# A change to a kernel

A Trainium2 kernel in raw Bass for eight cores. Each change is traced through the code before it is run; then its result is given, and at the end why.

## The inputs

From the reference program:

~~~python
kernel_name = 'mk_seq_preln_d1_jaxref_1024_676e24'
def setup_inputs(seed: int = 0):
    np.random.seed(seed)
    _w = jnp.asarray
    def _L0_attn_setup():
        import jax, jax.numpy as jnp
        import numpy as np
        key = jax.random.key(seed)
        k1, k2, k3 = jax.random.split(key, 3)
        B, S, D, N = (2, 2048, 1024, 16)
        H = D // N
        x = jax.random.normal(k1, (B, S, D), dtype=jnp.float32)
        W_qkv = jax.random.normal(k2, (N, D, 3 * H), dtype=jnp.float32) / np.sqrt(D).astype(np.float32)
        W_out = jax.random.normal(k3, (N, H, D), dtype=jnp.float32) / np.sqrt(D).astype(np.float32)
        return {'x': x, 'W_qkv': W_qkv, 'W_out': W_out}
    _L0_attn_in = _L0_attn_setup()
    def _L0_ffn_setup():
        import jax, jax.numpy as jnp
        import numpy as np
        B, S, D = (4, 2048, 1024)
        N_EXPERTS, EXPERT_SIZE = (16, 256)
        WIDTH = N_EXPERTS * EXPERT_SIZE
        key = jax.random.key(seed)
        k_x, k_w1, k_w2, k_g = jax.random.split(key, 4)
        x = jax.random.normal(k_x, (B, S, D), dtype=jnp.float32)
        w1 = jax.random.normal(k_w1, (D, WIDTH), dtype=jnp.float32) / np.sqrt(D).astype(np.float32)
        b1 = jnp.zeros((WIDTH,), dtype=jnp.float32)
        w2 = jax.random.normal(k_w2, (WIDTH, D), dtype=jnp.float32) / np.sqrt(WIDTH).astype(np.float32)
        b2 = jnp.zeros((D,), dtype=jnp.float32)
        return {'x': x, 'w1': w1, 'b1': b1, 'w2': w2, 'b2': b2}
    _L0_ffn_in = _L0_ffn_setup()
    _d = {
        "L0_attn_x": _L0_attn_in["x"],
        "L0_attn_W_qkv": _L0_attn_in["W_qkv"],
        "L0_attn_W_out": _L0_attn_in["W_out"],
        "L0_ffn_w1": _L0_ffn_in["w1"],
        "L0_ffn_b1": _L0_ffn_in["b1"],
        "L0_ffn_w2": _L0_ffn_in["w2"],
        "L0_ffn_b2": _L0_ffn_in["b2"],
    }
    _x0 = _d["L0_attn_x"]
    _d["L0_attn_x"] = jax.random.normal(jax.random.fold_in(jax.random.key(seed), 1), (8, 2048, 1024), dtype=_x0.dtype)
    del _x0
    return _d
~~~

## The kernel

This version passes the check below.

~~~python
import numpy as np
from contextlib import ExitStack
import concourse.bass as bass
import concourse.mybir as mybir
from concourse.bass_utils import run_bass_kernel_spmd
F32 = mybir.dt.float32
BF16 = mybir.dt.bfloat16
AF = mybir.ActivationFunctionType
ALU = mybir.AluOpType
AP = bass.AP
S = 2048
D = 1024
NH = 16
HD = 64
NPAIR = NH // 2
TC = 16
DC = 8
W1N = 4096
NWW = 32
TF = 512
NG = S // TF
EPS = 1e-5
NEG = -1e10
STEPS = [(qb, j) for qb in range(4) for j in range(4 * qb + 4)]
NST = len(STEPS)
NSTEP = NPAIR * NST
FILL = [8 if j == 0 else 0 if j == 4 * qb + 3 else 1 for qb, j in STEPS]
def step_cols(n):
    pair, si = divmod(n, NST)
    qb, j = STEPS[si]
    qlo = max(128 * j, 512 * qb)
    return pair, qb, j, qlo, 512 * (qb + 1) - qlo, qlo - 512 * qb
def is_last(n):
    qb, j = STEPS[n % NST]
    return j == 4 * qb + 3
def build_program():
    nc = bass.Bass("TRN2", target_bir_lowering=False)
    x_d = nc.dram_tensor("x", [S, D], F32, kind="ExternalInput")
    wqk_d = nc.dram_tensor("wqk", [NPAIR, 128, DC * 256], F32, kind="ExternalInput")
    wv_d = nc.dram_tensor("wv", [2, 128, DC * 512], F32, kind="ExternalInput")
    wout_d = nc.dram_tensor("wout", [NH, HD, D], F32, kind="ExternalInput")
    w1_d = nc.dram_tensor("w1", [D, W1N], F32, kind="ExternalInput")
    b1_d = nc.dram_tensor("b1", [128, NWW], F32, kind="ExternalInput")
    w2_d = nc.dram_tensor("w2", [W1N, D], F32, kind="ExternalInput")
    b2_d = nc.dram_tensor("b2", [1, D], F32, kind="ExternalInput")
    identf_d = nc.dram_tensor("identf", [128, 128], F32, kind="ExternalInput")
    maskd_d = nc.dram_tensor("maskd", [128, 128], F32, kind="ExternalInput")
    y_d = nc.dram_tensor("y", [S, D], F32, kind="ExternalOutput")
    w1b_d = nc.dram_tensor("w1b", [8, 128, DC * 512], BF16, kind="Internal")
    w2b_d = nc.dram_tensor("w2b", [128, NWW * D], BF16, kind="Internal")
    with ExitStack() as ctx:
        def sb(name, shape, dt):
            return ctx.enter_context(nc.sbuf_tensor(name, shape, dt))
        def sem(name):
            return ctx.enter_context(nc.semaphore(name))
        x_sb = sb("x_sb", [128, TC, D], F32)
        lnf_sb = sb("lnf_sb", [128, DC, S], BF16)
        wstage = sb("wstage", [128, 8, 1024], BF16)
        identb = sb("identb_sb", [128, 128], BF16)
        maskd = sb("maskd_sb", [128, 128], BF16)
        b1c_sb = sb("b1c_sb", [128, NWW], F32)
        ones_sb = sb("ones_sb", [128, 128], BF16)
        with nc.sbuf_tensor("wqk0_sb", [128, DC * 256], BF16) as wqk0_sb:
            pass
        b2_sb = sb("b2_sb", [128, D], F32)
        WBp_sb = sb("WBp_sb", [128, NPAIR, HD], F32)
        with nc.sbuf_tensor("lntm_sb", [128, 4, D], BF16) as lntm_sb:
            pass
        osc_sb = sb("osc_sb", [128, 2, 1024], F32)
        bst_sb = sb("bst_sb", [128, 2, 12], F32)
        bag_sb = sb("bag_sb", [128, 16, 2], F32)
        rsd_sb = sb("rsd_sb", [128, 16, 2], F32)
        cst_sb = sb("cst_sb", [128, 1], F32)
        actx = ExitStack()
        def asb(name, shape, dt):
            return actx.enter_context(nc.sbuf_tensor(name, shape, dt))
        v_all = asb("v_all", [128, TC, NPAIR, 192], BF16)
        qpair = asb("qpair", [128, 2, S], BF16)
        with nc.sbuf_tensor("k0_sb", [128, S], BF16):
            with nc.sbuf_tensor("wout_sb", [128, DC, D], BF16) as wout_sb:
                pass
        kpair = asb("kpair", [128, 2, S], BF16)
        p_sb = asb("p_sb", [128, 3, 1024], BF16)
        rec_sb = asb("rec_sb", [128, 512], F32)
        t_sb = asb("t_sb", [128, TC, 128], BF16)
        actx.close()
        w2hi_sb = sb("w2hi_sb", [128, 16, D], BF16)
        h1_sb = sb("h1_sb", [128, NWW, TF], BF16)
        lnf2_sb = sb("lnf2_sb", [128, 2, DC, TF], BF16)
        with nc.psum_tensor([128, 8, 1024], BF16) as arenab:
            pass
        arena = ctx.enter_context(nc.psum_tensor([128, 8, 512], F32))
        AR = 8 * 512
        def bankap(b, n=512, row0=0, rows=128):
            return AP(arena, row0 * AR + b * 512, [[AR, rows], [1, n]])
        def w2ap(ww, col):
            if ww < 16:
                return AP(lnf_sb, ww * D + col, [[16 * D, 128], [1, 512]])
            return AP(w2hi_sb, (ww - 16) * D + col, [[16 * D, 128], [1, 512]])
        def slotap(s, dims):
            return AP(wstage, s * 1024, [[8 * 1024, 128]] + dims)
        x_in = [sem(f"x_in{c}") for c in range(TC)]
        cst_in, mask_in, b1_in = sem("cst_in"), sem("mask_in"), sem("b1_in")
        wout_in = [sem(f"wout_in{i}") for i in range(4)]
        wv_in = [sem(f"wv_in{i}") for i in range(2)]
        wqk0_in = sem("wqk0_in")
        wqk_in = [sem(f"wqk_in{i}") for i in range(4)]
        w1_cast, w2_cast = sem("w1_cast"), sem("w2_cast")
        w1b_in = [sem(f"w1b_in{i}") for i in range(2)]
        w2b_in = [sem(f"w2b_in{i}") for i in range(4)]
        b2_in, y_out = sem("b2_in"), sem("y_out")
        pe_wb, pe_tp, pe_v, pe_qk = sem("pe_wb"), sem("pe_tp"), sem("pe_v"), sem("pe_qk")
        pe_s, pe_pv = sem("pe_s"), sem("pe_pv")
        pe_f1, pe_f2 = sem("pe_f1"), sem("pe_f2")
        act_rstd, act_lnf, act_v = sem("act_rstd"), sem("act_lnf"), sem("act_v")
        act_p, act_rec = sem("act_p"), sem("act_rec")
        dve_init, dve_wb, dve_st = sem("dve_init"), sem("dve_wb"), sem("dve_st")
        dve_ln, dve_qk = sem("dve_ln"), sem("dve_qk")
        dve_oc, dve_t = sem("dve_oc"), sem("dve_t")
        dve_h1, dve_y = sem("dve_h1"), sem("dve_y")
        pool_b2, pool_ones = sem("pool_b2"), sem("pool_ones")
        def sync(e):
            for c in range(TC):
                e.dma_start(
                    x_sb[:, c, :], AP(x_d, c * 128 * D, [[D, 128], [1, D]])
                ).then_inc(x_in[c], 16)
            e.dma_start(b1c_sb[:, :], b1_d.ap()).then_inc(b1_in, 16)
            def w1_load(n):
                e.dma_start(
                    slotap(4 * (n % 2), [[1, DC * 512]]),
                    AP(w1b_d, (n % 8) * 128 * DC * 512, [[DC * 512, 128], [1, DC * 512]]),
                ).then_inc(w1b_in[n % 2], 16)
            e.wait_ge(w1_cast, 16 * 8)
            for n in range(2):
                e.wait_ge(pe_qk, 56 + 8 * n)
                w1_load(n)
            e.wait_ge(w2_cast, 16 * 8)
            for i in range(4):
                if i == 2:
                    e.wait_ge(pe_pv, NSTEP)
                buf = lnf_sb if i < 2 else w2hi_sb
                e.dma_start(
                    AP(buf, (i % 2) * 8 * D, [[16 * D, 128], [1, 8 * D]]),
                    AP(w2b_d, i * 8 * D, [[NWW * D, 128], [1, 8 * D]]),
                ).then_inc(w2b_in[i], 16)
            for g in range(NG):
                for n in range(8 * g + 2, min(8 * g + 10, 8 * NG)):
                    e.wait_ge(pe_f1, 4 * (n - 2) + 4)
                    w1_load(n)
                for i in range(8 * g, 8 * g + 8):
                    e.wait_ge(dve_y, i + 1)
                    e.dma_start(
                        AP(y_d, (i // 2) * 128 * D + 512 * (i % 2), [[D, 128], [1, 512]]),
                        x_sb[:, i // 2, 512 * (i % 2):512 * (i % 2) + 512],
                    ).then_inc(y_out, 16)
            e.wait_ge(b1_in, 16)
            for c in range(TC):
                e.wait_ge(x_in[c], 16)
            for i in range(4):
                e.wait_ge(w2b_in[i], 16)
            for i in range(2):
                e.wait_ge(w1b_in[i], 16 * 16)
            e.wait_ge(y_out, 16 * 8 * NG)
        def gpsimd(e):
            e.dma_start(identb[:, :], identf_d.ap()).then_inc(cst_in, 16)
            e.dma_start(maskd[:, :], maskd_d.ap()).then_inc(mask_in, 16)
            e.dma_start(
                wqk0_sb[:, :], AP(wqk_d, 0, [[DC * 256, 128], [1, DC * 256]])
            ).then_inc(wqk0_in, 16)
            for h in range(2):
                if h == 1:
                    e.wait_ge(x_in[11], 16)
                e.dma_start(
                    slotap(4 * h, [[1, DC * 512]]),
                    AP(wv_d, h * 128 * DC * 512, [[DC * 512, 128], [1, DC * 512]]),
                ).then_inc(wv_in[h], 16)
            e.wait_ge(x_in[TC - 1], 16)
            for k in range(4):
                e.dma_start(
                    wout_sb[:, 2 * k:2 * k + 2, :],
                    AP(wout_d, k * 256 * D, [[D, 128], [128 * D, 2], [1, D]]),
                ).then_inc(wout_in[k], 16)
            e.memset(
                AP(v_all, 64, [[TC * NPAIR * 192, 128], [192, TC * NPAIR], [1, 64]]), 1.0
            ).then_inc(pool_ones)
            for n in range(1, NPAIR):
                if n <= 4:
                    e.wait_ge(pe_v, TC if n <= 2 else 2 * TC)
                else:
                    e.wait_ge(pe_qk, 8 * (n - 4) + 8)
                e.dma_start(
                    slotap(2 * ((n - 1) % 4), [[1, DC * 256]]),
                    AP(wqk_d, n * 128 * DC * 256, [[DC * 256, 128], [1, DC * 256]]),
                ).then_inc(wqk_in[(n - 1) % 4], 16)
                if n == 4:
                    e.dma_start(b2_sb[:, :], AP(b2_d, 0, [[0, 128], [1, D]])).then_inc(b2_in, 16)
                if n >= 4:
                    for k in range(2 * n - 8, 2 * n - 6):
                        e.dma_start(
                            AP(w1b_d, k * 128 * DC * 512, [[DC * 512, 128], [512, DC], [1, 512]]),
                            AP(w1_d, 512 * k, [[W1N, 128], [128 * W1N, DC], [1, 512]]),
                        ).then_inc(w1_cast, 16)
                        e.dma_start(
                            AP(w2b_d, 4 * k * D, [[NWW * D, 128], [D, 4], [1, D]]),
                            AP(w2_d, 4 * k * 128 * D, [[D, 128], [128 * D, 4], [1, D]]),
                        ).then_inc(w2_cast, 16)
            e.wait_ge(b2_in, 16)
            for c in range(TC):
                e.wait_ge(dve_ln, TC + c + 1)
                e.tensor_add(x_sb[:, c, :], x_sb[:, c, :], b2_sb[:, :]).then_inc(pool_b2)
            e.wait_ge(cst_in, 16)
            e.wait_ge(mask_in, 16)
            e.wait_ge(w1_cast, 16 * 8)
            e.wait_ge(w2_cast, 16 * 8)
            for i in range(4):
                e.wait_ge(wout_in[i], 16)
            e.wait_ge(wqk0_in, 16)
            for i in range(2):
                e.wait_ge(wv_in[i], 16)
            for i in range(4):
                e.wait_ge(wqk_in[i], 32 if i < 3 else 16)
        def tensor(e):
            def transposes(buf, bank):
                for dc in range(DC):
                    mm = e.transpose(
                        AP(arenab, bank * 1024 + dc * 128, [[2 * AR, 128], [1, 128]]),
                        lntm_sb[:, buf, dc * 128:(dc + 1) * 128], identb[:, :])
                mm.then_inc(pe_tp)
            def ln1_transposes(c):
                e.wait_ge(dve_ln, c + 1)
                if c >= 2:
                    e.wait_ge(act_lnf, c - 1)
                transposes(c % 4, c % 2)
            def v_half(u):
                h, c = divmod(u, TC)
                if c == 0:
                    e.wait_ge(wv_in[h], 16)
                if u >= 4:
                    e.wait_ge(act_v, u - 3)
                for dc in range(DC):
                    mm = e.matmul(
                        bankap(2 + u % 4),
                        lnf_sb[:, dc, c * 128:(c + 1) * 128],
                        AP(wstage, 4 * h * 1024 + dc * 512, [[8 * 1024, 128], [1, 512]]),
                        start=(dc == 0), stop=(dc == DC - 1),
                        skip_group_check=True)
                mm.then_inc(pe_v)
            def qk(pair, m):
                ch, dc = divmod(m, DC)
                g, isk, done = ch // 2, ch % 2, 8 * pair + ch
                if pair == 0 and m == 0:
                    e.wait_ge(wqk0_in, 16)
                elif m == 0:
                    e.wait_ge(wqk_in[(pair - 1) % 4], 16 * ((pair - 1) // 4 + 1))
                if pair == 0 and dc == 0:
                    e.wait_ge(act_lnf, 4 * g + 4)
                if dc == 0 and done >= 2:
                    e.wait_ge(dve_qk, done - 1)
                mm = e.matmul(
                    bankap(6 + isk),
                    wqk0_sb[:, dc * 256 + isk * 128:dc * 256 + isk * 128 + 128]
                    if pair == 0 else
                    AP(wstage, ((pair - 1) % 4) * 2048 + dc * 256 + isk * 128,
                       [[8 * 1024, 128], [1, 128]]),
                    lnf_sb[:, dc, g * 512:(g + 1) * 512],
                    start=(dc == 0), stop=(dc == DC - 1), skip_group_check=True)
                if dc == DC - 1:
                    mm.then_inc(pe_qk)
            def score(n):
                pair, qb, j, qlo, w, off = step_cols(n)
                pr, bank = pair % 2, 2 * (n % 2)
                if j == 0:
                    e.wait_ge(dve_qk, 8 * pair + 2 * qb + 2)
                for h in range(2):
                    mm = e.matmul(
                        AP(arena, (bank + h) * 512 + off, [[AR, 128], [1, w]]),
                        kpair[h * 64:(h + 1) * 64, pr, j * 128:(j + 1) * 128],
                        qpair[h * 64:(h + 1) * 64, pr, qlo:qlo + w],
                        start=True, stop=True, skip_group_check=True)
                if qlo == 128 * j:
                    if n == 0:
                        e.wait_ge(mask_in, 16)
                    for h in range(2):
                        mm = e.matmul(
                            AP(arena, (bank + h) * 512 + off, [[AR, 128], [1, 128]]),
                            maskd[:, :], identb[:, :],
                            start=False, stop=True, skip_group_check=True)
                mm.then_inc(pe_s)
            def pv(n):
                pair, qb, j, _, w, off = step_cols(n)
                for h in range(2):
                    mm = e.matmul(
                        AP(arena, (4 + h) * 512 + off, [[AR, 128], [1, w]]),
                        v_all[:, j, pair, 64 * h:64 * h + 128],
                        AP(p_sb, (n % 3) * 1024 + h * 512, [[3 * 1024, 128], [1, w]]),
                        start=(j == 0), stop=(j == 4 * qb + 3), skip_group_check=True)
                mm.then_inc(pe_pv)
            e.wait_ge(cst_in, 16)
            for c in range(4):
                ln1_transposes(c)
            for g in range(4):
                for m in range(16 * g, 16 * g + 16):
                    qk(0, m)
                for t in range(4):
                    v_half(4 * g + t)
                    if g < 3 and t in (1, 2):
                        ln1_transposes(4 * g + 2 * t + 2)
                        ln1_transposes(4 * g + 2 * t + 3)
            e.wait_ge(dve_init, 1)
            for c in range(TC):
                if c == 12:
                    e.wait_ge(act_lnf, TC)
                    for kc in range(DC):
                        if kc % 2 == 0:
                            e.wait_ge(wout_in[kc // 2], 16)
                        for h in range(2):
                            mm = e.matmul(
                                bankap(h), ones_sb[:, 0:128],
                                wout_sb[:, kc, h * 512:(h + 1) * 512],
                                start=(kc == 0), stop=(kc == DC - 1), skip_group_check=True)
                    mm.then_inc(pe_wb)
                if c == TC - 1:
                    e.wait_ge(dve_wb, 1)
                    score(0)
                v_half(TC + c)
            e.wait_ge(act_v, 2 * TC - 2)
            score(1)
            e.wait_ge(act_v, 2 * TC)
            e.wait_ge(pool_ones, 1)
            for n in range(NSTEP):
                pair, qb, j, _, _, _ = step_cols(n)
                m = sum(FILL[:n % NST])
                fill = range(m, m + FILL[n % NST]) if pair + 1 < NPAIR else ()
                e.wait_ge(act_p, n + 1)
                if n + 2 < NSTEP:
                    score(n + 2)
                if j == 0:
                    for m in fill:
                        qk(pair + 1, m)
                    if n > 0:
                        e.wait_ge(dve_oc, 2 * (4 * pair + qb))
                pv(n)
                if j > 0:
                    for m in fill:
                        qk(pair + 1, m)
            e.wait_ge(dve_oc, 8 * NPAIR)
            for t in range(4):
                e.wait_ge(dve_ln, TC + t + 1)
                transposes(t, 4 + t)
            for g in range(NG):
                e.wait_ge(act_lnf, TC + 4 * g + 4)
                for ww in range(NWW):
                    n = NWW * g + ww
                    if ww % 4 == 0:
                        e.wait_ge(w1b_in[(n // 4) % 2], 16 * (n // 8 + 1))
                    if n >= 4:
                        e.wait_ge(dve_h1, n - 3)
                    for dc in range(DC):
                        mm = e.matmul(
                            bankap(ww % 4, TF),
                            AP(wstage, 4 * ((n // 4) % 2) * 1024 + dc * 512 + (ww % 4) * 128,
                               [[8 * 1024, 128], [1, 128]]),
                            lnf2_sb[:, g % 2, dc, :],
                            start=(dc == 0), stop=(dc == DC - 1), skip_group_check=True)
                    mm.then_inc(pe_f1)
                    if g + 1 < NG and ww in (16, 18, 20, 22):
                        t = (ww - 16) // 2
                        e.wait_ge(dve_ln, TC + 4 * (g + 1) + t + 1)
                        if t >= 2:
                            e.wait_ge(act_lnf, TC + 4 * (g + 1) + t - 1)
                        transposes(t, 4 + t % 2)
                for i in range(8 * g, 8 * g + 8):
                    c2, dh = (i // 2) % 4, i % 2
                    if i >= 2:
                        e.wait_ge(dve_y, i - 1)
                    for ww in range(NWW):
                        if i == 0 and ww % 8 == 0:
                            e.wait_ge(w2b_in[ww // 8], 16)
                        if i == 8 * g and ww >= 28:
                            e.wait_ge(dve_h1, NWW * g + ww + 1)
                        mm = e.matmul(
                            bankap(6 + dh), h1_sb[:, ww, 128 * c2:128 * c2 + 128],
                            w2ap(ww, 512 * dh),
                            start=(ww == 0), stop=(ww == NWW - 1), skip_group_check=True)
                    mm.then_inc(pe_f2)
        def scalar(e):
            def rstd(k, i0, n, st):
                e.wait_ge(dve_st, st)
                e.activation(
                    AP(rsd_sb, i0 * 2, [[32, 128], [2, n]]),
                    AP(bag_sb, i0 * 2 + 1, [[32, 128], [2, n]]),
                    AF.Ln, bias=cst_sb[:, 0:1])
                e.drain()
                e.activation(
                    AP(rsd_sb, i0 * 2 + 1, [[32, 128], [2, n]]),
                    AP(rsd_sb, i0 * 2, [[32, 128], [2, n]]),
                    AF.Exp, scale=-0.5).then_inc(act_rstd)
            def lnf_evict(idx, dst, bank):
                e.wait_ge(pe_tp, idx + 1)
                e.activation(
                    dst, AP(arenab, bank * 1024, [[2 * AR, 128], [128, 8], [1, 128]]),
                    AF.Identity).then_inc(act_lnf)
            def ln1_evict(c):
                lnf_evict(c, lnf_sb[:, :, c * 128:c * 128 + 128], c % 2)
            def v_evict(u):
                h, c = divmod(u, TC)
                e.wait_ge(pe_v, u + 1)
                e.activation(
                    AP(v_all, c * NPAIR * 192 + 4 * h * 192,
                       [[TC * NPAIR * 192, 128], [192, 4], [128, 2], [1, HD]]),
                    AP(arena, (2 + u % 4) * 512, [[AR, 128], [128, 4], [64, 2], [1, HD]]),
                    AF.Identity).then_inc(act_v)
            e.wait_ge(dve_init, 2)
            for i in range(2):
                rstd(i, 2 * i, 2, 2 * i + 2)
                ln1_evict(2 * i)
                ln1_evict(2 * i + 1)
            for g in range(4):
                for i in range(2):
                    if g < 3:
                        c = 4 * g + 4 + 2 * i
                        rstd(c // 2, c, 2, c + 2)
                    v_evict(4 * g + 2 * i)
                    if g < 3 and i == 1:
                        ln1_evict(c - 2)
                        ln1_evict(c - 1)
                    v_evict(4 * g + 2 * i + 1)
                if g < 3:
                    ln1_evict(c)
                    ln1_evict(c + 1)
            for c in range(TC):
                v_evict(TC + c)
            def reciprocal(ep):
                e.wait_ge(dve_oc, 2 * ep + 2)
                if ep >= 1:
                    e.wait_ge(dve_t, ep)
                e.activation(rec_sb[0:64, :], osc_sb[64:128, ep % 2, 0:512], AF.Ln)
                e.activation(rec_sb[64:128, :], osc_sb[0:64, ep % 2, 512:1024], AF.Ln)
                e.drain()
                e.activation(rec_sb[:, :], rec_sb[:, :], AF.Exp, scale=-1.0).then_inc(act_rec)
            ep = 0
            for n in range(NSTEP):
                _, _, _, _, w, off = step_cols(n)
                e.wait_ge(pe_s, n + 1)
                if n >= 3:
                    e.wait_ge(pe_pv, n - 2)
                e.activation(
                    AP(p_sb, (n % 3) * 1024, [[3 * 1024, 128], [512, 2], [1, w]]),
                    AP(arena, 2 * (n % 2) * 512 + off, [[AR, 128], [512, 2], [1, w]]),
                    AF.Exp, scale=0.125).then_inc(act_p)
                if n >= 3 and is_last(n - 3):
                    reciprocal(ep)
                    ep += 1
            reciprocal(ep)
            for g in range(NG):
                rstd(8 + g, 4 * (g % 2), 4, TC + 4 * g + 4)
                for t in range(4):
                    lnf_evict(
                        TC + 4 * g + t, lnf2_sb[:, g % 2, :, t * 128:t * 128 + 128],
                        4 + t if g == 0 else 4 + t % 2)
        def vector(e):
            def stats(src, idx):
                pb = idx % 2
                e.drain()
                e.bn_stats(bst_sb[:, pb, 0:6], x_sb[:, src, 0:512])
                e.bn_stats(bst_sb[:, pb, 6:12], x_sb[:, src, 512:1024])
                e.drain()
                e.bn_aggr(bag_sb[:, idx, :], bst_sb[:, pb, :]).then_inc(dve_st)
            def normalize(k, src, idx, buf, used):
                if used > 0:
                    e.wait_ge(pe_tp, used)
                e.drain()
                e.wait_ge(act_rstd, k + 1)
                e.tensor_scalar(
                    lntm_sb[:, buf, :], x_sb[:, src, :],
                    bag_sb[:, idx, 0:1], rsd_sb[:, idx, 1:2],
                    op0=ALU.subtract, op1=ALU.mult).then_inc(dve_ln)
            def qk_evict(pair, ch):
                dst = kpair if ch % 2 else qpair
                g = ch // 2
                e.wait_ge(pe_qk, 8 * pair + ch + 1)
                e.tensor_copy(
                    dst[:, pair % 2, g * 512:(g + 1) * 512], bankap(6 + ch % 2)
                ).then_inc(dve_qk)
            def o_copy(n):
                pair, qb, _, _, _, _ = step_cols(n)
                ep = 4 * pair + qb
                e.wait_ge(pe_pv, n + 1)
                for h in range(2):
                    e.tensor_copy(
                        osc_sb[:, ep % 2, h * 512:(h + 1) * 512], bankap(4 + h)
                    ).then_inc(dve_oc)
            def o_finish(ep):
                pair, qb = divmod(ep, 4)
                e.wait_ge(act_rec, ep + 1)
                e.tensor_mul(
                    AP(rec_sb, 0, [[512, 128], [32, 16], [1, 32]]),
                    AP(rec_sb, 0, [[512, 128], [32, 16], [1, 32]]),
                    AP(WBp_sb, pair * HD + 16 * qb, [[NPAIR * HD, 128], [1, 16], [0, 32]]))
                e.drain()
                for h in range(2):
                    for par in range(2):
                        e.tensor_mul(
                            AP(t_sb, par * 64 * TC * 128 + h * 64 + 16 * qb,
                               [[TC * 128, 64], [128, TC], [1, 16]]),
                            AP(osc_sb, h * 64 * 2048 + (ep % 2) * 1024 + h * 512 + par,
                               [[2048, 64], [2, TC], [32, 16]]),
                            AP(rec_sb, h * 64 * 512 + par, [[512, 64], [2, TC], [32, 16]]))
                e.drain()
                xs = AP(x_sb, 128 * pair + 16 * qb, [[TC * D, 128], [D, TC], [64, 2], [1, 16]])
                e.tensor_add(
                    xs, xs,
                    AP(t_sb, 16 * qb, [[TC * 128, 128], [128, TC], [64, 2], [1, 16]]),
                ).then_inc(dve_t)
            e.memset(ones_sb[:, :], 1.0).then_inc(dve_init)
            e.memset(cst_sb[:, 0:1], EPS).then_inc(dve_init)
            for i in range(8):
                for c in (2 * i, 2 * i + 1):
                    e.wait_ge(x_in[c], 16)
                    stats(c, c)
                for c in (2 * i, 2 * i + 1):
                    normalize(i, c, c, c % 4, c - 3)
                if i >= 2 and i % 2 == 0:
                    qk_evict(0, i - 2)
                    qk_evict(0, i - 1)
            qk_evict(0, 6)
            qk_evict(0, 7)
            e.wait_ge(pe_wb, 1)
            for h in range(2):
                cp = e.tensor_copy(
                    WBp_sb[64 * h:64 * h + 64, :, :],
                    AP(arena, 64 * h * AR + 64 * h, [[AR, 64], [128, NPAIR], [1, HD]]))
            cp.then_inc(dve_wb)
            ep = 0
            for n in range(NSTEP):
                pair, si = divmod(n, NST)
                if n >= 4 and is_last(n - 4):
                    o_finish(ep)
                    ep += 1
                if pair + 1 < NPAIR:
                    for ch in range(sum(FILL[:si]) // DC, sum(FILL[:si + 1]) // DC):
                        qk_evict(pair + 1, ch)
                if is_last(n):
                    o_copy(n)
            e.drain()
            o_finish(ep)
            for t in range(4):
                stats(t, t)
            for t in range(4):
                normalize(8, t, t, t, TC)
            e.wait_ge(b1_in, 16)
            for g in range(NG):
                i0 = 4 * ((g + 1) % 2)
                for ww in range(NWW):
                    e.wait_ge(pe_f1, NWW * g + ww + 1)
                    e.tensor_scalar(
                        h1_sb[:, ww, :], bankap(ww % 4, TF), b1c_sb[:, ww:ww + 1], 0.0,
                        op0=ALU.add, op1=ALU.max).then_inc(dve_h1)
                    if g + 1 < NG:
                        if ww in (1, 3, 5, 7):
                            t = ww // 2
                            stats(4 * (g + 1) + t, i0 + t)
                        if ww in (11, 12, 13, 14):
                            t = ww - 11
                            normalize(9 + g, 4 * (g + 1) + t, i0 + t, t, TC + 4 * g + 4)
                for i in range(8 * g, 8 * g + 8):
                    c, dh = i // 2, i % 2
                    e.wait_ge(pe_f2, i + 1)
                    if dh == 0:
                        e.wait_ge(pool_b2, c + 1)
                    e.tensor_add(
                        x_sb[:, c, 512 * dh:512 * dh + 512], bankap(6 + dh),
                        x_sb[:, c, 512 * dh:512 * dh + 512]).then_inc(dve_y)
        with nc.Block() as block:
            block.sync(sync)
            block.gpsimd(gpsimd)
            block.tensor(tensor)
            block.vector(vector)
            block.scalar(scalar)
    return nc
def kernel(L0_attn_x, L0_attn_W_qkv, L0_attn_W_out, L0_ffn_w1, L0_ffn_b1,
           L0_ffn_w2, L0_ffn_b2):
    x = np.ascontiguousarray(np.asarray(L0_attn_x, dtype=np.float32))
    wqkv = np.ascontiguousarray(np.asarray(L0_attn_W_qkv, dtype=np.float32))
    wqk = np.ascontiguousarray(
        wqkv[:, :, :128].reshape(NPAIR, 2, DC, 128, 2, HD).transpose(0, 3, 2, 4, 1, 5)
    ).reshape(NPAIR, 128, DC * 256)
    wv = np.ascontiguousarray(
        wqkv[:, :, 128:].reshape(2, NH // 2, DC, 128, HD).transpose(0, 3, 2, 1, 4)
    ).reshape(2, 128, DC * 512)
    wout = np.ascontiguousarray(np.asarray(L0_attn_W_out, dtype=np.float32))
    w1 = np.ascontiguousarray(np.asarray(L0_ffn_w1, dtype=np.float32))
    b1 = np.ascontiguousarray(np.asarray(L0_ffn_b1, dtype=np.float32).reshape(NWW, 128).T)
    w2 = np.ascontiguousarray(np.asarray(L0_ffn_w2, dtype=np.float32))
    b2 = np.ascontiguousarray(np.asarray(L0_ffn_b2, dtype=np.float32)).reshape(1, -1)
    identf = np.eye(128, dtype=np.float32)
    maskd = np.triu(np.full((128, 128), NEG, dtype=np.float32), 1)
    nc = build_program()
    in_maps = []
    for b in range(8):
        in_maps.append({
            "x": np.ascontiguousarray(x[b]),
            "wqk": wqk, "wv": wv, "wout": wout, "w1": w1, "b1": b1,
            "w2": w2, "b2": b2, "identf": identf, "maskd": maskd,
        })
    res = run_bass_kernel_spmd(nc, in_maps, core_ids=list(range(8)))
    out = np.stack([np.asarray(r["y"]) for r in res.results], axis=0)
    return out
~~~

## The check

Each version is built for the chip and then run in the instruction-level simulator with its race detector on. The run must end, and the outputs must be finite and agree with the reference within bounds. A version can fail by a data race, a semaphore race, a deadlock, NaN or inf, wrong values, a read of memory that it has not written, or a refusal by the build. The simulator fills memory that was never written with NaN and refuses most reads of bytes that still belong to an earlier tile.

## Change 1, to the kernel above

~~~diff
--- before.py
+++ after.py
@@ -70,7 +70,7 @@
         bst_sb = sb("bst_sb", [128, 2, 12], F32)
         bag_sb = sb("bag_sb", [128, 16, 2], F32)
         rsd_sb = sb("rsd_sb", [128, 16, 2], F32)
-        cst_sb = sb("cst_sb", [128, 1], F32)
+        cst_sb = sb("cst_sb", [128, 2], F32)
         actx = ExitStack()
         def asb(name, shape, dt):
             return actx.enter_context(nc.sbuf_tensor(name, shape, dt))
@@ -112,6 +112,7 @@
         pe_wb, pe_tp, pe_v, pe_qk = sem("pe_wb"), sem("pe_tp"), sem("pe_v"), sem("pe_qk")
         pe_s, pe_pv = sem("pe_s"), sem("pe_pv")
         pe_f1, pe_f2 = sem("pe_f1"), sem("pe_f2")
+        act_qk = sem("act_qk")
         act_rstd, act_lnf, act_v = sem("act_rstd"), sem("act_lnf"), sem("act_v")
         act_p, act_rec = sem("act_p"), sem("act_rec")
         dve_init, dve_wb, dve_st = sem("dve_init"), sem("dve_wb"), sem("dve_st")
@@ -163,13 +164,13 @@
             e.wait_ge(y_out, 16 * 8 * NG)
         def gpsimd(e):
             e.dma_start(identb[:, :], identf_d.ap()).then_inc(cst_in, 16)
-            e.dma_start(maskd[:, :], maskd_d.ap()).then_inc(mask_in, 16)
             e.dma_start(
                 wqk0_sb[:, :], AP(wqk_d, 0, [[DC * 256, 128], [1, DC * 256]])
             ).then_inc(wqk0_in, 16)
             for h in range(2):
                 if h == 1:
                     e.wait_ge(x_in[11], 16)
+                    e.dma_start(maskd[:, :], maskd_d.ap()).then_inc(mask_in, 16)
                 e.dma_start(
                     slotap(4 * h, [[1, DC * 512]]),
                     AP(wv_d, h * 128 * DC * 512, [[DC * 512, 128], [1, DC * 512]]),
@@ -180,6 +181,7 @@
                     wout_sb[:, 2 * k:2 * k + 2, :],
                     AP(wout_d, k * 256 * D, [[D, 128], [128 * D, 2], [1, D]]),
                 ).then_inc(wout_in[k], 16)
+            e.wait_ge(dve_ln, TC)
             e.memset(
                 AP(v_all, 64, [[TC * NPAIR * 192, 128], [192, TC * NPAIR], [1, 64]]), 1.0
             ).then_inc(pool_ones)
@@ -206,7 +208,7 @@
                         ).then_inc(w2_cast, 16)
             e.wait_ge(b2_in, 16)
             for c in range(TC):
-                e.wait_ge(dve_ln, TC + c + 1)
+                e.wait_ge(dve_ln, TC + 4 * (c // 4) + 4)
                 e.tensor_add(x_sb[:, c, :], x_sb[:, c, :], b2_sb[:, :]).then_inc(pool_b2)
             e.wait_ge(cst_in, 16)
             e.wait_ge(mask_in, 16)
@@ -254,8 +256,10 @@
                     e.wait_ge(wqk_in[(pair - 1) % 4], 16 * ((pair - 1) // 4 + 1))
                 if pair == 0 and dc == 0:
                     e.wait_ge(act_lnf, 4 * g + 4)
-                if dc == 0 and done >= 2:
-                    e.wait_ge(dve_qk, done - 1)
+                if dc == 0 and 2 <= done < 10:
+                    e.wait_ge(act_qk, done - 1)
+                elif dc == 0 and done >= 10:
+                    e.wait_ge(dve_qk, done - 9)
                 mm = e.matmul(
                     bankap(6 + isk),
                     wqk0_sb[:, dc * 256 + isk * 128:dc * 256 + isk * 128 + 128]
@@ -269,8 +273,10 @@
             def score(n):
                 pair, qb, j, qlo, w, off = step_cols(n)
                 pr, bank = pair % 2, 2 * (n % 2)
-                if j == 0:
-                    e.wait_ge(dve_qk, 8 * pair + 2 * qb + 2)
+                if j == 0 and pair == 0:
+                    e.wait_ge(act_qk, 2 * qb + 2)
+                elif j == 0:
+                    e.wait_ge(dve_qk, 8 * (pair - 1) + 2 * qb + 2)
                 for h in range(2):
                     mm = e.matmul(
                         AP(arena, (bank + h) * 512 + off, [[AR, 128], [1, w]]),
@@ -298,14 +304,19 @@
             e.wait_ge(cst_in, 16)
             for c in range(4):
                 ln1_transposes(c)
-            for g in range(4):
-                for m in range(16 * g, 16 * g + 16):
-                    qk(0, m)
-                for t in range(4):
-                    v_half(4 * g + t)
-                    if g < 3 and t in (1, 2):
-                        ln1_transposes(4 * g + 2 * t + 2)
-                        ln1_transposes(4 * g + 2 * t + 3)
+            for m in range(16):
+                qk(0, m)
+            for u in range(3):
+                v_half(u)
+            for c in range(4, TC, 2):
+                ln1_transposes(c)
+                ln1_transposes(c + 1)
+                v_half(c - 1)
+                v_half(c)
+                if c % 4 == 2:
+                    for m in range(4 * (c - 2), 4 * (c - 2) + 16):
+                        qk(0, m)
+            v_half(TC - 1)
             e.wait_ge(dve_init, 1)
             for c in range(TC):
                 if c == 12:
@@ -410,24 +421,35 @@
                        [[TC * NPAIR * 192, 128], [192, 4], [128, 2], [1, HD]]),
                     AP(arena, (2 + u % 4) * 512, [[AR, 128], [128, 4], [64, 2], [1, HD]]),
                     AF.Identity).then_inc(act_v)
+            def qk_evict(ch):
+                dst = kpair if ch % 2 else qpair
+                g = ch // 2
+                e.wait_ge(pe_qk, ch + 1)
+                e.activation(
+                    dst[:, 0, g * 512:(g + 1) * 512], bankap(6 + ch % 2), AF.Identity
+                ).then_inc(act_qk)
             e.wait_ge(dve_init, 2)
+            e.activation(cst_sb[:, 1:2], cst_sb[:, 0:1], AF.Ln)
             for i in range(2):
                 rstd(i, 2 * i, 2, 2 * i + 2)
                 ln1_evict(2 * i)
                 ln1_evict(2 * i + 1)
-            for g in range(4):
-                for i in range(2):
-                    if g < 3:
-                        c = 4 * g + 4 + 2 * i
-                        rstd(c // 2, c, 2, c + 2)
-                    v_evict(4 * g + 2 * i)
-                    if g < 3 and i == 1:
-                        ln1_evict(c - 2)
-                        ln1_evict(c - 1)
-                    v_evict(4 * g + 2 * i + 1)
-                if g < 3:
-                    ln1_evict(c)
-                    ln1_evict(c + 1)
+            rstd(2, 4, 2, 6)
+            qk_evict(0)
+            qk_evict(1)
+            for u in range(3):
+                v_evict(u)
+            for c in range(4, TC, 2):
+                ln1_evict(c)
+                ln1_evict(c + 1)
+                v_evict(c - 1)
+                if c + 2 < TC:
+                    rstd(c // 2 + 1, c + 2, 2, c + 4)
+                v_evict(c)
+                if c % 4 == 2:
+                    qk_evict((c - 2) // 2)
+                    qk_evict((c - 2) // 2 + 1)
+            v_evict(TC - 1)
             for c in range(TC):
                 v_evict(TC + c)
             def reciprocal(ep):
@@ -520,11 +542,6 @@
                     stats(c, c)
                 for c in (2 * i, 2 * i + 1):
                     normalize(i, c, c, c % 4, c - 3)
-                if i >= 2 and i % 2 == 0:
-                    qk_evict(0, i - 2)
-                    qk_evict(0, i - 1)
-            qk_evict(0, 6)
-            qk_evict(0, 7)
             e.wait_ge(pe_wb, 1)
             for h in range(2):
                 cp = e.tensor_copy(
~~~

### Trace

**Step 1. The hunks, in order.**
- `cst_sb` grows from one to two fp32 columns.
- A semaphore `act_qk` is added.
- `gpsimd`: the `maskd` load moves behind `wait_ge(x_in[11], 16)`. `wait_ge(dve_ln, TC)` precedes the memset of `v_all`. The b2 adds wait for `TC + 4*(c//4) + 4`.
- `qk`: the bank reuse wait (banks 6, 7) becomes `act_qk` for done 2..9 and `dve_qk >= done - 9` after that.
- `score`: pair 0 waits on `act_qk`, later pairs on `dve_qk` lowered by 8.
- `tensor` prologue: a new interleave of transposes (banks 0, 1), V halves (banks 2..5) and qk (banks 6, 7).
- `scalar`: a new `qk_evict(ch)`, an early `Ln` into `cst_sb[:, 1:2]`, and a reordered prologue.
- `vector`: the pair 0 evictions are removed.

**Step 2. Does `cst_sb` still fit?**
- Common part in bytes per partition: x 65536, lnf 32768, wstage 16384, identb, maskd and ones 768, b1c 128, b2 4096, WBp 2048, osc 8192, bst 96, bag and rsd 256, cst 8. Total 130280.
- The FFN part adds 32768 + 32768 + 16384 = 81920, giving 212200.
- The attention part adds 77824, giving 208104.
- The Trainium skill's SBUF page gives 224 KiB less 16 KiB, about 208 KiB. Four more bytes fit, with about 600 left.

`lntm_sb` is 8192 bytes and lies exactly over `osc_sb`, ahead of `cst_sb`, so the new column has no alias.

**Step 3. The early `Ln`.** It reads column 0, written by the second DVE memset, and follows `e.wait_ge(dve_init, 2)`. Column 1 has no reader. SBUF to SBUF on ScalarE is legal. Nothing is wrong here.

**Step 4. The Pool waits.** Can `wait_ge(dve_ln, TC)` block a producer of its own condition? The sixteen LN1 normalizes need x loads, `act_rstd` and `pe_tp`. PE needs `cst_in`, `wqk0_in` and `wv_in[0]`, all issued before the wait. `wout` is issued before it too. The wait is met.

The b2 adds wait for 20, 24, 28, 32. `dve_ln` reaches 16 + 16 = 32. For c=0 the first FFN normalizes give 20 before DVE needs `pool_b2 >= 1`. For c=4, 24 comes from ww 11..14 of g=0, before `i = 8`. No cycle. The mask load is still covered by `mask_in` at `score(0)`.

**Step 5. Counts of the split semaphore.**
- done=2 waits `act_qk >= 1`, so ch 0 has left bank 6. done=9 waits 8, so ch 7 has left bank 7.
- done=10 waits `dve_qk >= 1`, and ch 0 of pair 1 is the first DVE eviction. The last, done=63, waits 54.
- `score` for pair 0, qb 3 needs 8. For pair 1, qb 0 it needs `dve_qk >= 2`; for pair 7, qb 3 it needs 56, which equals the seven DVE pairs times 8.

The vector loop keeps `wait_ge(pe_qk, 8 * pair + ch + 1)` for pairs 1 to 7. The counts agree. ACT's copy to bf16 `qpair`/`kpair` slot 0 reads fp32 PSUM behind `pe_qk`. `wout_sb` starts 4096 bytes into `kpair`, so it touches slot 1 only, not slot 0.

**Step 6. Does the new PE/ACT interleave deadlock?**
- PE: T0..T3, ch 0, 1, V0, V1, V2; then T4, T5, V3, V4; T6, T7, V5, V6, ch 2, 3; T8, T9, V7, V8; and so on to T14, T15, V13, V14, ch 6, 7, V15.
- ACT: rstd 0, L0, L1, rstd 1, L2, L3, rstd 2, q0, q1, v0, v1, v2; then L4, L5, v3, rstd 3, v4; L6, L7, v5, rstd 4, v6, q2, q3; and so on.

T4 needs `dve_ln >= 5`, from rstd 2, which is ahead. T6 needs rstd 3, which follows v3, and V3 precedes T6. The last trip, c=14, has no rstd; rstd 7 was made at c=12. ch 2 needs q0. No cycle appears.

**Step 7. Who orders the V halves after the LN evictions?** `v_half(u)` reads `lnf_sb[:, dc, c * 128:(c + 1) * 128]`, written by `ln1_evict(c)`. Its own waits are only `wv_in[h]` at c=0 and, for u >= 4, `e.wait_ge(act_v, u - 3)`. In the old order `qk(0, 16*g)` first waited `act_lnf >= 4*g + 4`, covering all four V halves of the group. That qk now follows them. The question is whether the transposes' waits replace it.

- V0..V3: after ch 0, which waited `act_lnf >= 4`. Covered.
- V4: needs `act_lnf >= 5`. Before it on PE are T4 (`act_lnf >= 3`) and T5 (`act_lnf >= 4`). Its own wait is `act_v >= 1`, met by v0. On ACT, v0 stands before L4. Nothing printed puts L4 before V4.

**Step 8. Could another wait imply it?** T5's `dve_ln >= 6` comes from DVE, whose normalize(5) waits `pe_tp >= 2` and `act_rstd >= 3`. rstd 2 is also before L4 on ACT. V3 has no `act_v` wait. No chain leads from L4 to V4. PE's FIFO gives only T4 before V4, while L4 runs on another engine after T4. T5 and V3's eight 512-column matmuls usually leave L4 some time, but that is timing, not an order. The architecture page of the Trainium skill says engines synchronise only through semaphores.

**Step 9. Other trips.**
- V5: T7 waited `act_lnf >= 6`. Covered.
- V6: needs 7, has 6 from T7. Its `act_v >= 3` is v2, before L4. Open.
- V8: needs 9, has 8 from T9. Its `act_v >= 5` is v4, before L8. Open.
- V14: needs 15, has 14 from T15. Its `act_v >= 11` is v10, which precedes L14. Open.
- V15: after ch 6, which waited 16. Covered.

Every even chunk from 4 to 14 is read without an order after its write. The second half of V comes after `act_lnf >= 16`.

**Step 10. Weighing.** Space, counts, operands and progress hold. The unordered pair is ACT's write of `lnf_sb` chunk 4 by `ln1_evict(4)` against PE's read in `v_half(4)`. With slower ACT timing the same spot could yield never-written bytes (NaN), but the missing order exists on every schedule, and the race detector should report it first. The forecast is a data race on `lnf_sb`.

Verdict before the run: it fails with a data race (chance of passing: 5 in 100).

### Result

The version failed with a data race.

~~~text
RaceCondition: Single-core race (core 0)
WRITE(lnf_sb) without proper synchronization with prior op READ(lnf_sb) which is PE instruction #97, but this WRITE is only synchronized with PE instructions through #80.
Prior Instruction I-432 :  PE Matmult out=[dt.float32@arena_44_set+1024:[[4096, 128], [1, 512]]] in=[dt.bfloat16@wstage_set:[[8192, 128], [1, 512]], dt.bfloat16@lnf_sb_set+512:[[16384, 128], [1, 128]]] start_tensor_calc=True stop_tensor_calc=False tile_size=(128, 128) tile_position=(0, 0) 
Current Instruction I-6886 : ACT Activation out=[dt.bfloat16@lnf_sb_set+512:[[16384, 128], [2048, 8], [1, 128]]] in=[dt.bfloat16@arenab_43_set:[[8192, 128], [1, 1024]], 0, 1, 0] func=ActivationFunctionType.Identity  update:S[act_lnf]++1
~~~

## Trying a fix

Steps 7 to 9 found it. PE #97 is `v_half(4)`'s first matmul; the write, `ln1_evict(4)` at `lnf_sb+512`, is ordered only through T4, #80. `v_half` must itself wait for chunk `c` in the first half, which also closes V6 to V14.

~~~diff
--- before.py
+++ after.py
@@ -236,4 +236,6 @@
             def v_half(u):
                 h, c = divmod(u, TC)
+                if h == 0:
+                    e.wait_ge(act_lnf, c + 1)
                 if c == 0:
                     e.wait_ge(wv_in[h], 16)
~~~

Each first-half V read now follows its own chunk's eviction. The risk is a deadlock: V4 waits for L4, which needs T4 and v2, both earlier. V6 waits for L6 behind v4, V8 for L8 behind v6, q2 and q3, and V14 for L14 behind v12; PE has issued every producer by then. Second-half reads already follow count 16. No count or buffer changes. A second hidden fault remains possible but none appears in the recount. Chance of passing: 94 in 100.

The patched version passed the check.

The pass confirms that the added wait ends the reported race and does not deadlock; the patched version was not run on a chip. It cures the fault and keeps every part of the change. For odd chunks, and for V0 and V2, the wait adds no order, since earlier PE waits reach their counts. It gives up the overlap of an even V half from 4 to 14 with its own eviction.

## Why change 1 failed

Each reader must be ordered after its own data's writer: where the writer is on another engine, by a wait of its own, by one earlier on its engine, or by a chain of waits. In the kernel before the change, `qk(0, 16 * g)` ran ahead of its group's V halves and waited `act_lnf >= 4 * g + 4`, which covered all four chunks.

The rule comes from the Trainium skill's architecture page: engines run in parallel and synchronise only through semaphores. On a chip `v_half(4)` could therefore read `lnf_sb` bytes that `ln1_evict(4)` has not yet written.

The trace in hindsight. Steps 7 and 8 decided it. One sentence of step 7 is too wide: "That qk now follows them" holds for the first three V halves of groups 1 to 3, while V7, V11 and V15 still come after their group's qk. The verdict does not rest on it. The recounts hold: 212200 bytes against about 208 KiB, the qk waits up to 54, the score wait of 56, and the open even chunks 4 to 14.

The message bears out step 8: no other wait implied the order. The same lack for the even chunks 6 to 14 was not reported separately; it follows from the code, and the patched version covers it with the same line. The patched version's pass showed no second fault behind the first. Step 10 ties the early read to slower ACT timing. The message names the read as the prior operation and the write as the current one, so the simulated run needed no slower ACT. It reported the race, and no NaN.

To carry over. When a change moves a consumer ahead of another instruction on its engine, list the semaphore values that instruction had already waited for. Recompute for each index whether the consumer's remaining waits still reach the value its own data needs; here odd chunks did and even ones from 4 did not.
